# A change to a kernel

A Trainium2 kernel in raw Bass. Each change is traced through the code before it is run; then its result is given, and at the end why.

## The inputs

From the reference program:

~~~python
kernel_name = 'mk_perceiver_d2_seqx_r2_5acb4f'
~~~

The reference program's inputs, by name, type and shape:

~~~text
x: float32 [32, 32, 512]
ctx_1024: float32 [32, 257, 512]
L0_xattn_Wq: float32 [512, 512]
L0_xattn_bq: float32 [512]
L0_xattn_Wk: float32 [512, 512]
L0_xattn_bk: float32 [512]
L0_xattn_Wv: float32 [512, 512]
L0_xattn_bv: float32 [512]
L0_xattn_Wo: float32 [512, 512]
L0_xattn_bo: float32 [512]
L0_attn_Wq: float32 [512, 512]
L0_attn_Wk: float32 [512, 512]
L0_attn_Wv: float32 [512, 512]
L0_attn_gate_w: float32 [512, 512]
L0_attn_gate_b: float32 [512]
L0_attn_p_w: float32 [512, 512]
L0_attn_p_b: float32 [512]
L0_attn_out_w: float32 [512, 512]
L0_attn_out_b: float32 [512]
L0_attn_clock_w: float32 [512, 16]
L0_attn_clock_b: float32 [16]
L0_attn_ln1_g: float32 [512]
L0_attn_ln1_b: float32 [512]
L0_attn_ln2_g: float32 [512]
L0_attn_ln2_b: float32 [512]
L0_attn_mlp_w1: float32 [512, 2048]
L0_attn_mlp_b1: float32 [2048]
L0_attn_mlp_w2: float32 [2048, 512]
L0_attn_mlp_b2: float32 [512]
L0_ffn_Wg: float32 [512, 2048]
L0_ffn_bg: float32 [2048]
L0_ffn_Wu: float32 [512, 2048]
L0_ffn_bu: float32 [2048]
L0_ffn_Wd: float32 [2048, 512]
L0_ffn_bd: float32 [512]
L0_ffn_Wq: float32 [512, 512]
L0_ffn_keys: float32 [4, 64, 2, 64]
L0_ffn_down_embed: float32 [2048, 512]
L0_ffn_up_embed: float32 [2048, 512]
L1_xattn_ln_g: float32 [512]
L1_xattn_ln_b: float32 [512]
L1_xattn_Wq: float32 [512, 1024]
L1_xattn_Wkv: float32 [512, 2048]
L1_xattn_Wm: float32 [512, 1024]
L1_xattn_Wo: float32 [1024, 512]
L1_xattn_bo: float32 [512]
L1_attn_A: float32 [128]
L1_attn_Wb: float32 [512, 128]
L1_attn_bb: float32 [128]
L1_attn_Wc: float32 [128, 512]
L1_attn_bc: float32 [512]
L1_attn_Wd: float32 [512, 512]
L1_attn_bd: float32 [512]
L1_attn_Wdelta: float32 [512, 128]
L1_attn_bdelta: float32 [128]
L1_ffn_fast_b: float32 [16, 16]
L1_ffn_w_fc: float32 [2048, 512]
L1_ffn_w_proj: float32 [512, 2048]
L1_ffn_u: float32 [2048, 16]
L1_ffn_v: float32 [16, 512]
L1_ffn_gate: float32 []
~~~

## The kernel

This version passes the check below. Parts that the changes do not touch are left out, as marked.

~~~python
import numpy as np
import concourse.bass as bass
from concourse import mybir
from contextlib import ExitStack
B, L, D = 32, 32, 512
N = B * L
M = 257
KT_ = D // 128
TT = N // 128
C2 = N // 512
F = 2048
NQ = F // 512
# ... lines 13 to 15 left out
INNER = HD1 * H1
# ... lines 17 to 20 left out
GROUPS = [(w, half) for w in ("dk", "dv", "dq") for half in range(2)]
EARLY = (0, 1, 2, 3, 5)
EPS = 1e-5
def constant_tables():
# ... lines 25 to 30 left out
    base = np.where(np.arange(32)[None, :] < 17, np.cos(ang), np.sin(ang))
# ... lines 32 to 58 left out
TABLE_AT, at = {}, 0
# ... lines 60 to 68 left out
COLUMN_AT, at = {}, 0
# ... lines 70 to 73 left out
def perceiver(nc, dram, out):
# ... lines 75 to 80 left out
    with ctx:
        def sb(name, shape, dt=f32):
            return ctx.enter_context(nc.sbuf_tensor(name, shape, dt))
        def sem(name):
            return ctx.enter_context(nc.semaphore(name))
        consts = sb("consts", [128, TABLE_COLS])
        cols = sb("cols", [128, COLUMN_COLS])
        def tab(name, rows=128):
            a, n = TABLE_AT[name]
            return consts[0:rows, a:a + n]
# ... lines 91 to 93 left out
        XT = sb("XT", [128, 4, N])
        small = sb("small", [128, 64])
        moments = sb("moments", [128, 96])
        scales = sb("scales", [128, 80])
# ... lines 98 to 103 stand in the diff
                return until_last.enter_context(nc.sbuf_tensor(name, shape, f32))
            Y = shared("Y", [128, 4, N])
            XN = shared("XN", [128, 4, N])
            H = shared("H", [128, 2, 4, N])
            arena = shared("arena", [128, 6, 4, 512])
            RN = 18048
            R = shared("R", [128, RN])
# ... lines 111 to 114 left out
        with ExitStack() as until_last:
            def part(name, shape):
                return until_last.enter_context(nc.sbuf_tensor(name, shape, f32r))
# ... lines 118 to 121 left out
            piece_high = part("piece_high", [128, PIECES, 4, 128])
            piece_low = part("piece_low", [128, PIECES, 4, 128])
            xn_high, xn_low = part("xn_high", [128, 4, N]), part("xn_low", [128, 4, N])
        with ExitStack() as until_last:
            def shared_r(name, shape):
                return until_last.enter_context(nc.sbuf_tensor(name, shape, f32r))
            over(10240)
# ... lines 129 to 136 stand in the diff
            over(1192)
            cth = shared_r("cth", [128, 4, 2, 256])
# ... lines 139 to 147 left out
        dx_low = y_low
# ... lines 149 to 159 left out
        with ExitStack() as until_last:
# ... lines 161 to 163 left out
            rank_eq, count_eq = small_ints("rank_eq", [128, 256, 8]), small_ints("count_eq", [128, 128, 8])
            iota8, rank8 = small_ints("iota8", [128, 64, 8]), small_ints("rank8", [128, 1, 8])
# ... lines 166 to 171 stand in the diff
            got, at = {}, 0
            for name, shape in spec:
                n = int(np.prod(shape))
                ap = base[:, at:at + n]
                if len(shape) == 2:
                    ap = ap.rearrange("p (a b) -> p a b", a=shape[0])
                elif len(shape) == 3:
                    ap = ap.rearrange("p (a b c) -> p a b c", a=shape[0], b=shape[1])
                got[name] = ap
                at += n
            assert at <= limit, (at, limit)
            return got
        banks = [ctx.enter_context(nc.psum_tensor(f"bank{i}", [128, 512], f32)) for i in range(8)]
        act_bank_full, act_bank_free = sem("act_bank_full"), sem("act_bank_free")
        dve_bank_full, dve_bank_free = sem("dve_bank_full"), sem("dve_bank_free")
        slot_full = [sem(f"slot_full{i}") for i in range(6)]
        spilled = [sem(f"spilled{i}") for i in range(2)]
# ... lines 189 to 194 stand in the diff
        in_small = sem("in_small")
        xn_tile = sem("xn_tile")
        a_std, a_var = sem("a_std"), sem("a_var")
        cx_ready, top_ready, topexp_ready = sem("cx_ready"), sem("top_ready"), sem("topexp_ready")
        w_ready, w_stored, m_loaded, mt_ready, m_zero = (sem("w_ready"), sem("w_stored"), sem("m_loaded"),
                                                         sem("mt_ready"), sem("m_zero"))
        n_var, n_std = sem("n_var"), sem("n_std")
        out_stored = sem("out_stored")
        S = {n: sem(n) for n in (
            "b_ckln", "b_clock", "b_gsp", "b_gcs", "b_gcp", "b_pdif", "b_pexp", "b_sq", "b_rn", "b_cos",
            "a_khi", "a_qhi", "a_whi", "a_wlo", "a_chi", "a_clo", "a_nm", "a_xn", "a_ahi", "a_ctx", "c_topin", "c_topexp", "c_p", "c_kb", "c_fac", "c_ee", "c_mul", "c_y", "c_wq",
            "w_high", "w_low", "x_high", "x_low", "h_high", "h_low",
            "d_self", "d_zero", "d_max", "d_ct", "d_chi", "d_clo", "d_whi", "d_wlo", "d_last",
            "d_lhi", "d_llo", "d_xhi", "d_xlo", "d_phi", "d_plo", "d_kv",
            "e_a", "e_sp", "e_cum", "e_exp", "e_hh", "e_wd", "e_wdb", "f_abs", "f_rs", "f_round", "f_tern",
            "f_vhi", "f_vlo", "f_yhi", "f_hi", "f_q", "f_lo", "f_zhi", "n_plain")}
        class Units:
            def __init__(self, banks):
                self.banks, self.at, self.n = banks, {}, 0
# ... lines 214 to 218 left out
        UA, UV = Units(banks[0:4]), Units(banks[4:8])
# ... lines 220 to 268 left out
        for g_, (w, half) in enumerate(GROUPS):
            plan((w, half), rows4(PROJ[w][0], 0, PROJ[w][1] + 512 * half), g_ % 2)
        for half in range(2):
            plan(("dw", half), rows4("L1_xattn_Wo", 512 * half), half)
        dp_used = {}
        piece_used = {}
        released = {}
        def W(name):
            return arena[:, slot_of[name], :, :]
# ... lines 278 to 288 left out
        NS = region([("st", (TT, 6)), ("mv", (TT, 2)), ("std", (1, TT)), ("std1", (1, TT)), ("ratio", (1, TT)), ("warm", (1, 1))],
                    base=moments, limit=96)
        RB = region([("v", (8, 16, 33)), ("ot", (4, N)), ("reset", (1, N)), ("ck", (1, N)), ("p", (4, 256)), ("p2", (1, N)),
                     ("out", (8, 128)), ("rg", (1, N)), ("cw", (4, 16)), ("t", (2, N)), ("pm", (1, 32)), ("lg", (1, N))])
        RC = region([("sim", (8, 512)), ("kb", (4, 128)), ("Tx", (8, PH, 32)), ("Ex", (8, PH, 32)), ("Ry", (8, PH, 64)),
# ... lines 294 to 297 left out
        RT = RC
        CWQ = XN[:, 2:4].rearrange("p a b -> p (a b)").rearrange("p (k n) -> p k n", k=4)
# ... lines 300 to 316 stand in the diff
        EE = [RC["sim"][:, 0:4].rearrange("p t n -> p (t n)"), RC["sim"][:, 4:8].rearrange("p t n -> p (t n)"),
              RC["s"].rearrange("p t n -> p (t n)")]
        ct = H[:, 0, 0:2, :].rearrange("p k (b m) -> p (k b m)", b=2).rearrange("p (k b m) -> p k b m", k=4, b=2)
        ct_first = arena[:, 3, :, :].rearrange("p k (b m) -> p k b m", b=2)
        def batch_keys(bb):
            keys = kts[bb // 2 % 2].rearrange("p o i m -> p o (i m)")
            return keys[:, :, 289 * (bb % 2):289 * (bb % 2) + 289]
# ... lines 324 to 330 stand in the diff
        RF = region([("z", (1, N)), ("z2", (1, N)), ("r", (4, 512))])
        vT = R[:, 9216:9280].rearrange("p (k n) -> p k n", k=4)
        u_raw, u_row, proj_row = R[:, 14568:16616], R[:, 16616:17128], R[:, 17128:17640]
        sum_in = [R[:, 14656:15168], arena[:, 2:4, :, :].rearrange("p s a b -> p (s a b)")[:, 3472:3984]]
        SCALE = region([("sums", (2, 16)), ("total", (1, 4)), ("s", (1, 20)), ("rs", (1, 20))], base=scales, limit=80)
# ... lines 336 to 367 left out
        def normed(eng, l, c):
            eng.wait_ge(act_bank_free, UA.at[("feat", l, c, 3)] + 1)
# ... lines 370 to 375 left out
        def tl(t):
            return slice(128 * t, 128 * t + 128)
        block = ctx.enter_context(nc.Block())
        @block.tensor
        def _(pe):
            stage = [0]
            mm = nc.tensor.matmul
# ... lines 383 to 387 left out
            def open_act(key):
                u = UA.new(key)
                if u >= 4:
                    pe.wait_ge(act_bank_free, u - 3)
                return UA.banks[u % 4]
            def open_dve(key):
                u = UV.new(key)
                if u >= 4:
                    pe.wait_ge(dve_bank_free, u - 3)
                return UV.banks[u % 4]
            def on_act(key):
                pe.wait_ge(act_bank_free, UA.at[key] + 1)
            def on_dve(key):
                pe.wait_ge(dve_bank_free, UV.at[key] + 1)
# ... lines 402 to 665 left out
            def split_linear(b, name, o, high, low, c, new=False):
                n = piece_no[(name, o)]
                pe.wait_ge(S["w_low"], n + 1)
                for k in range(4):
                    if new:
                        pe.wait_ge(S["x_low"], 4 * c + k + 1)
                    wh, wl = piece_high[:, n % PIECES, k, :], piece_low[:, n % PIECES, k, :]
# ... lines 673 to 728 left out
            def factors_in(n):
# ... lines 730 to 733 left out
                linear(b[:, :], W(("ce", j)), tl(t % 4), Y, ch(t // 4)).then_inc(act_bank_full, 1)
# ... lines 735 to 743 left out
            def factors_out(n):
# ... lines 745 to 756 left out
                else:
                    linear(b[:, :], W(("cf", j)), tl(t % 4), SJ[j % 3], ch(t // 4)).then_inc(dve_bank_full, 1)
# ... lines 759 to 780 left out
            def memory(pr, units):
                pe.wait_ge(S["d_clo"], pr + 1)
                for o in units:
                    b = open_dve(("mem", pr, o)) if o in (2, 3) else open_act(("mem", pr, o))
                    for k in range(4):
                        wh, wl = wmh[:, o // 4, k, tl(o % 4)], wml[:, o // 4, k, tl(o % 4)]
                        for n_, (w_, c_) in enumerate(((wh, cth), (wh, ctl), (wl, cth))):
                            last = mm(b[:, :].rearrange("p (a c) -> p a c", a=2), w_, c_[:, k, :, :],
                                      start=(k == 0 and n_ == 0), stop=(k == 3 and n_ == 2))
                    last.then_inc(dve_bank_full if o in (2, 3) else act_bank_full, 1)
            def last_memory():
                on_act(("mrow", 1))
                b = open_act("m256")
                for o in range(OT1):
                    last = nc.tensor.transpose(b[:, 32 * o:32 * o + 32], last_rows[0:32, tl(o)], tab("ident", 32)[:, 0:32])
# ... lines 796 to 801 stand in the diff
                        for o in range(4):
                            n = 4 * g_ + o
# ... lines 804 to 817 stand in the diff
                        b = open_dve(("vt", bb, blk, half))
                        for o in range(4):
                            last = nc.tensor.transpose(b[:, tl(o)], kts[bb // 2 % 2][:, 4 * half + o, bb % 2, 128 * blk:128 * blk + 128],
                                                       tab("ident"))
# ... lines 822 to 845 left out
                        last = nc.tensor.transpose(b[:, tl(g)], probs(bb, g, 128 * blk, 128), tab("ident"))
# ... lines 847 to 852 left out
            def weighted(bb):
# ... lines 854 to 856 left out
                def part(lhs, rhs, first, row, stop):
                    for g in range(4):
                        for c in range(4):
                            a = 128 * (4 * (g // 2) + c) + 64 * (g % 2)
                            last = mm(b[32 * c:32 * c + 32, 64 * g:64 * g + 64], lhs[:, 128 * g + 32 * c:128 * g + 32 * c + 32],
                                      rhs[:, a:a + 64], start=(first and g == 0), stop=stop, tile_position=(row, 32 * c),
                                      skip_group_check=True)
# ... lines 864 to 870 stand in the diff
            pe.wait_ge(S["d_wlo"], 2)
# ... lines 872 to 874 left out
            pe.wait_ge(S["d_llo"], 1)
            for h in range(2):
                b = open_act(("mrow", h))
# ... lines 878 to 891 left out
            for pr in range(PAIRS):
# ... lines 893 to 899 left out
                pe.wait_ge(S["d_self"], pr + 1)
# ... lines 901 to 904 left out
                    out_rows(pr - 1)
# ... lines 906 to 916 stand in the diff
                prob_blocks(b0)
# ... lines 918 to 965 left out
            def ed_then(b, o, c):
                mm(b[:, :], RE["wc"][:, 0, tl(o)], RE["hh"][:, 0, ch(c)], start=False, stop=True).then_inc(dve_bank_full, 1)
# ... lines 968 to 991 left out
            def low_rank_mix(c):
                on_act(("z", c))
                b = open_act(("z2", c))
                mm(b[0:LR, :], FB, RF["z"][0:16, 0, ch(c)], start=True, stop=True).then_inc(act_bank_full, 1)
# ... lines 996 to 1051 left out
        def _(act):
            end_stage, step = common(act, act_step)
            fn = nc.scalar.activation
            def unit(key):
                u = UA.at[key]
                act.wait_ge(act_bank_full, u + 1)
                return UA.banks[u % 4]
            def copy_out(dst, src):
                fn(dst, src, ACT.Copy).then_inc(act_bank_free, 1)
# ... lines 1061 to 1297 left out
            def hidden_high(u):
                j, o, c = u // 8, u // 2 % 4, u % 2
                vrow(("cu", j, o, c))
                fn(hid_high[:, o, ch(c)], RC["s"][:, u % 4, :], ACT.Copy).then_inc(S["h_high"], 1)
            for j in range(NQ):
                for o in range(4):
                    for c in range(C2):
# ... lines 1305 to 1310 left out
                        fn(RC["s"][:, u % 4, :], b[:, :], ACT.Silu, bias=col("L0_ffn_bg", 4 * j + o)
                           ).then_inc(act_bank_free, 1)
# ... lines 1313 to 1327 left out
            def hidden(j, t):
                b = unit(("ce", j, t))
                fn(SJ[j % 3][:, t % 4, ch(t // 4)], b[:, :], ACT.Silu).then_inc(act_bank_free, 1)
# ... lines 1331 to 1333 left out
            act.wait_ge(dve_bank_full, UV.at[("cd", 3, C2 - 1, 3)] + 1)
# ... lines 1335 to 1337 left out
            for n in range(4, TT * NQ):
# ... lines 1339 to 1343 left out
                elif j < NQ:
                    if j >= 3 and t == 0:
                        act.wait_ge(dve_bank_full, UV.at[("cf", j - 3, TT - 1)] + 1)
                    hidden(j, t)
            act.wait_ge(S["d_last"], 16)
            fn(last_high[:, :, :], last_raw, ACT.Copy).then_inc(S["d_lhi"], 1)
            act.wait_ge(dve_bank_full, UV.at[("cf", 1, TT - 1)] + 1)
            for h in range(2):
                act.wait_ge(slot_full[slot_of[("dm", h)]], 16 * load_no[("dm", h)])
                fn(wmh[:, h], W(("dm", h)), ACT.Copy).then_inc(S["d_whi"], 1)
# ... lines 1354 to 1356 left out
            fn(cth[:, :, :, :], ct_first, ACT.Copy).then_inc(S["d_chi"], 1)
            features(3, 0)
            end_stage()
            def split_high(pr):
                act.wait_ge(S["d_ct"], 32 * (pr + 1))
                act.wait_ge(act_bank_full, UA.at[("mem", pr - 1, OT1 - 1)] + 1)
                fn(cth[:, :, :, :], ct, ACT.Copy).then_inc(S["d_chi"], 1)
# ... lines 1364 to 1378 stand in the diff
                    b = unit(("sc", bb, g))
                    act.wait_ge(S["d_max"], 2 * bb + g // 2 + 1)
# ... lines 1381 to 1387 stand in the diff
                b = unit(("ot", pr))
                at_ = 64 * (pr % (CB // 2))
                copy_out(OUT1[:, :, at_:at_ + 64].rearrange("p o (i q) -> p i o q", i=2),
                         b[:, :].rearrange("p (i o q) -> p i o q", i=2, o=8))
            deviations(3, 1)
            fn(dx_high[:, :, ch(0)], XN[:, :, ch(0)], ACT.Copy).then_inc(S["d_xhi"], 1)
# ... lines 1394 to 1396 left out
            for c, more in ((1, (7,)),):
                features(3, c)
                normed(act, 3, c)
                fn(dx_high[:, :, ch(c)], XN[:, :, ch(c)], ACT.Copy).then_inc(S["d_xhi"], 1)
                memory(0, more)
            for h in range(2):
# ... lines 1403 to 1419 stand in the diff
            for pr in range(PAIRS):
# ... lines 1421 to 1438 left out
            act.wait_ge(act_bank_free, UA.at[("lt", 4, 3)] + 1)
# ... lines 1440 to 1443 left out
            fn(small[:, 34:35], small[:, 33:34], ACT.Ln, bias=tab("one")).then_inc(S["e_a"], 1)
# ... lines 1445 to 1447 left out
            for c in range(C2):
# ... lines 1449 to 1451 left out
                fn(RE["z"][:, 0, ch(c)], b[:, :], ACT.Identity, bias=col("L1_attn_bdelta")).then_inc(act_bank_free, 1)
            act.wait_ge(act_bank_free, UA.at[("dl", C2 - 1)] + 1)
# ... lines 1454 to 1463 left out
            fn(v_parts[:, 0], vT, ACT.Copy).then_inc(S["f_vhi"], 1)
            for n in range(2, 4):
                ternary(n)
            def inputs(c):
                for k in range(4):
                    fn(Yh[:, k, ch(c)], unit(("feat", 5, c, k))[:, :], ACT.Copy).then_inc(S["f_yhi"], 1)
# ... lines 1470 to 1473 left out
            def low_rank_mix(c):
                fn(Z2[:, ch(c)], unit(("z2", c))[0:LR, :], ACT.Copy, scale=col("gate", 0, LR)).then_inc(S["f_zhi"], 1)
# ... lines 1476 to 1478 left out
            act.wait_ge(act_bank_free, UA.at[("z2", 0)] + 1)
            def f_up(j, c, outs=range(4)):
                if j:
                    act.wait_ge(dve_bank_full, UV.at[("fp", j - 1, c, 3)] + 1)
                for o in outs:
# ... lines 1484 to 1487 left out
                    fn(RF["r"][:, n % 4, :], b[:, :], ACT.Relu, scale=SCALE["s"][:, 0, 4 * j + o:4 * j + o + 1]
                       ).then_inc(act_bank_free, 1)
                    act.wait_ge(act_bank_free, UA.at[("ff", j, c, o)] + 1)
# ... lines 1491 to 1493 left out
            act.wait_ge(act_bank_free, UA.at[("feat", 5, 1, 3)] + 1)
# ... lines 1495 to 1510 left out
        def _(dve):
            end_stage, step = common(dve, dve_step)
            v = nc.vector
            def unit(key):
                u = UV.at[key]
                dve.wait_ge(dve_bank_full, u + 1)
                return UV.banks[u % 4]
# ... lines 1518 to 1905 left out
            def weigh(j, t):
# ... lines 1907 to 1909 left out
                v.tensor_tensor(x, b[:, :].rearrange("p (e n) -> p e n", e=4), x, ALU.mult).then_inc(dve_bank_free, 1)
# ... lines 1911 to 1915 left out
            for j in range(NQ):
                for o in range(4):
                    for c in range(C2):
# ... lines 1919 to 1924 left out
                        v.scalar_tensor_tensor(RC["s"][:, u % 4, :], b[:, :], col("L0_ffn_bu", 4 * j + o), RC["s"][:, u % 4, :],
                                               ALU.add, ALU.mult).then_inc(dve_bank_free, 1)
# ... lines 1927 to 1949 left out
            def from_factors(n):
                j, t = n // TT, n % TT
                if n >= STEPS - 4:
                    b = unit(("cf", j, t))
                    v.tensor_tensor(XT[:, :, tl(t)], b[:, :].rearrange("p (o n) -> p o n", o=4), XT[:, :, tl(t)], ALU.add
                                    ).then_inc(dve_bank_free, 1)
                else:
                    add_to_stream(("cf", j, t), t % 4, t // 4)
            def memory_low(h):
                dve.wait_ge(S["d_whi"], h + 1)
                v.tensor_tensor(wml[:, h], W(("dm", h)), wmh[:, h].bitcast(f32), ALU.subtract).then_inc(S["d_wlo"], 1)
# ... lines 1961 to 1970 left out
            dve.wait_ge(S["d_lhi"], 1)
            v.tensor_tensor(last_low[:, :, :], last_raw, last_high[:, :, :].bitcast(f32), ALU.subtract).then_inc(S["d_llo"], 1)
# ... lines 1973 to 1978 left out
            v.tensor_tensor(ctl[:, :, :, :], ct_first, cth[:, :, :, :].bitcast(f32), ALU.subtract).then_inc(S["d_clo"], 1)
            end_stage()
            memory_low(1)
            def split_low(pr):
                dve.wait_ge(S["d_chi"], pr + 1)
                v.tensor_tensor(ctl[:, :, :, :], ct, cth[:, :, :, :].bitcast(f32), ALU.subtract
                                ).then_inc(S["d_clo"], 1)
# ... lines 1986 to 1993 stand in the diff
                        b = unit(("vt", bb, blk, half))
                        v.tensor_copy(RD["vt"][:, 2 * (bb % 2) + blk, 512 * half:512 * half + 512], b[:, :]).then_inc(dve_bank_free, 1)
            def maxima(bb):
                for half in range(2):
                    x = 16 + 4 * (bb % 2) + 2 * half
                    for par in range(2):
                        u = UA.at[("sc", bb, 2 * half + par)]
# ... lines 2001 to 2004 left out
            def memory(pr):
# ... lines 2006 to 2012 stand in the diff
                v.tensor_tensor(RDx["aot"][:, i, :].rearrange("p (g d) -> p g d", g=4),
                                b[:, 0:256].rearrange("p (g d) -> p g d", g=4),
                                small[:, 24 + 4 * i:28 + 4 * i].unsqueeze(2).to_broadcast([128, 4, 64]), ALU.mult
                                ).then_inc(dve_bank_free, 1)
            def output(cc):
                for o in range(4):
                    x = XT[:, o, cs(cc)]
                    v.scalar_tensor_tensor(x, unit(("dw", cc, o))[:, 0:CT], col("L1_xattn_bo", o), x, ALU.add, ALU.add
                                           ).then_inc(dve_bank_free, 1)
# ... lines 2022 to 2025 left out
            for c in range(C2):
                dve.wait_ge(S["d_xhi"], c + 1)
                v.tensor_tensor(dx_low[:, :, ch(c)], XN[:, :, ch(c)], dx_high[:, :, ch(c)].bitcast(f32), ALU.subtract
                                ).then_inc(S["d_xlo"], 1)
# ... lines 2030 to 2034 left out
            for pr in range(PAIRS):
# ... lines 2036 to 2038 left out
                values(b1)
# ... lines 2040 to 2048 stand in the diff
                    for blk in range(2):
                        v.tensor_copy(RD["pt"][:, 2 * (bb % 2) + blk, :], unit(("prT", bb, blk))[:, :]).then_inc(dve_bank_free, 1)
                v.tensor_copy(RDx["ptail"][:, 0, :], unit(("ptail", pr))[:, :]).then_inc(dve_bank_free, 1)
                if pr + 2 < PAIRS:
                    split_low(pr + 2)
                elif pr == PAIRS - 1:
# ... lines 2055 to 2079 left out
            def rounded_up(n, j):
                row = unit(("rs", j))
                def factors():
                    at_ = slice(512 * j, 512 * j + 512)
                    dve.wait_ge(in_small, 112)
                    v.tensor_tensor(u_row[0:LR], u_raw[0:LR, at_], row[0:LR, :], ALU.mult).then_inc(dve_bank_free, 1)
# ... lines 2086 to 2090 left out
            v.tensor_copy(proj_row, unit(("rs", "p"))[:, :]).then_inc(dve_bank_free, 1)
# ... lines 2092 to 2105 left out
            for c in range(C2):
                b = unit(("bb", c))
                v.scalar_tensor_tensor(bbar[:, ch(c)], b[:, :], col("L1_attn_bb"), dl[:, ch(c)], ALU.add, ALU.mult
                                       ).then_inc(dve_bank_free, 1)
# ... lines 2110 to 2116 left out
            dve.wait_ge(dve_bank_free, UV.at[("bb", C2 - 1)] + 1)
# ... lines 2118 to 2123 left out
            v.tensor_tensor(v_parts[:, 1], vT, v_parts[:, 0].bitcast(f32), ALU.subtract).then_inc(S["f_vlo"], 1)
# ... lines 2125 to 2132 left out
            def inputs_low(c):
                if c:
                    on_act(("ff", 0, 0, 2))
                for k in range(4):
                    dve.wait_ge(S["f_yhi"], 4 * c + k + 1)
                    b = UA.banks[UA.at[("feat", 5, c, k)] % 4]
                    v.tensor_tensor(Yl[:, k, ch(c)], b[:, :], Yh[:, k, ch(c)].bitcast(f32), ALU.subtract).then_inc(act_bank_free, 1)
# ... lines 2140 to 2142 left out
            def low_rank(c):
                dve.wait_ge(S["f_zhi"], c + 1)
                v.scalar_tensor_tensor(Z2[32:48, ch(c)], UA.banks[UA.at[("z2", c)] % 4][32:48, :],
                                       cols[32:48, COLUMN_AT["gate"]:COLUMN_AT["gate"] + 1], Z2[32:48, ch(c)].bitcast(f32),
                                       ALU.mult, ALU.subtract).then_inc(act_bank_free, 1)
# ... lines 2148 to 2153 left out
            def f_add(j, c):
                for o in range(4):
                    x = XT[:, o, ch(c)]
                    v.scalar_tensor_tensor(x, unit(("fp", j, c, o))[:, :], SCALE["s"][:, 0, 16 + o:17 + o], x, ALU.mult, ALU.add
                                           ).then_inc(dve_bank_free, 1)
# ... lines 2159 to 2177 left out
        def _(pool):
# ... lines 2179 to 2185 left out
            pool.wait_ge(dve_bank_full, UV.at[("cu", NQ - 1, 3, C2 - 1)] + 1)
            pool.wait_ge(S["h_low"], 32 + 8 * NQ)
            for c in range(C2):
                for k in range(4):
                    g.tensor_tensor(Y[:, k, ch(c)], y_high[:, k, ch(c)].bitcast(f32), y_low[:, k, ch(c)].bitcast(f32), ALU.add
# ... lines 2191 to 2214 stand in the diff
            for n in range(8 * NQ):
                pool.wait_ge(S["f_hi"], n + 1)
# ... lines 2217 to 2219 left out
        def _(sp):
# ... lines 2221 to 2231 left out
            sp.dma_start(ctm, dram["ctx32"]).then_inc(in_ctx32, 16)
            sp.dma_start(consts[:, :], dram["tables"]).then_inc(in_consts, 16)
            sp.dma_start(cols[:, :], dram["columns"]).then_inc(in_consts, 16)
            sp.dma_start(xtm, dram["x_tokens"]).then_inc(in_xtm, 16)
            for i in range(2):
                sp.dma_start(RA["bias"][:, i, :], dram["first_bias"][i:i + 1, :].to_broadcast([128, D])).then_inc(in_small, 16)
            load(0)
            load(1)
            sp.wait_ge(dve_bank_full, UV.at[("ldk", TT - 1)] + 1)
            sp.wait_ge(act_bank_full, UA.at[("ldk", TT - 2)] + 1)
            sp.dma_start(ctxT32[:, :, :], dram["ctx32T"]).then_inc(S["a_ctx"], 16)
            load(2)
            load(3)
            sp.dma_start(XT[:, :, :], dram["xT"].rearrange("(k p) n -> p k n", p=128)).then_inc(in_xT, 16)
# ... lines 2246 to 2253 left out
            for b4 in range(4):
                sp.dma_start(RA["m"][32 * b4:32 * b4 + 32, :, 32 * b4:32 * b4 + 32], skew[b4]).then_inc(m_loaded, 16)
# ... lines 2256 to 2261 left out
            sp.dma_start(RB["cw"], dram["L0_attn_clock_w"].rearrange("(k p) n -> p k n", p=128)).then_inc(in_small, 16)
# ... lines 2263 to 2271 left out
            sp.dma_start(RC["kb"], dram["key_blocks"]).then_inc(S["c_kb"], 16)
            sp.dma_start(last_raw, dram["ctx_lastT"].rearrange("(k p) b -> p k b", p=128)).then_inc(S["d_last"], 16)
# ... lines 2274 to 2276 left out
                load(i)
            two = dram["ctxT"].rearrange("(k p) (b m) -> p k b m", p=128, m=M)
# ... lines 2279 to 2291 stand in the diff
                             ).then_inc(q_full[pr % 2], 16)
            load(D_FIRST)
# ... lines 2294 to 2299 left out
            load_ct(1, ct)
            at_ = D_FIRST + 4
# ... lines 2302 to 2312 stand in the diff
            def load_sums(n):
                if n >= 2:
                    sp.wait_ge(S["f_abs"], n - 1)
                i = n % 16
                src = dram["w_fc"][128 * i:128 * i + 128, :] if n < 16 else \
                    dram["w_proj"][128 * (i // 4):128 * (i // 4) + 128, 512 * (i % 4):512 * (i % 4) + 512]
# ... lines 2319 to 2332 left out
            sp.wait_ge(dve_bank_full, UV.at[("mem", PAIRS - 1, 3)] + 1)
            sp.dma_start(e_delta_b, dram["L1_delta_b"].rearrange("(k p) n -> p k n", p=128)).then_inc(S["e_wdb"], 16)
# ... lines 2335 to 2340 left out
            sp.dma_start(u_raw[0:LR, :], dram["uT"]).then_inc(in_small, 16)
            sp.dma_start(RE["wc"][:, 0, :], dram["L1_attn_Wc"]).then_inc(in_small, 16)
            sp.dma_start(vT, dram["vT"].rearrange("(k p) n -> p k n", p=128)).then_inc(in_small, 16)
            sp.dma_start(FB, dram["fast_bT"]).then_inc(in_small, 16)
# ... lines 2345 to 2347 left out
            for c in range(C2):
                for o in range(4):
                    sp.wait_ge(dve_bank_free, UV.at[("fp", NQ - 1, c, o)] + 1)
# ... lines 2351 to 2383 left out
    for part in range(2):
# ... lines 2385 to 2399 left out
    return got
# ... lines 2401 to 2412 stand in the diff
    return np.ascontiguousarray(r.results[0]["out_xT"].T).reshape(B, L, D)
~~~

## The check

Each version is built for the chip and then run in the instruction-level simulator with its race detector on. The run must end, and the outputs must be finite and agree with the reference within bounds. A version can fail by a data race, a semaphore race, a deadlock, NaN or inf, wrong values, a read of memory that it has not written, or a refusal by the build. The simulator fills memory that was never written with NaN and refuses most reads of bytes that still belong to an earlier tile.

## Change 1, to the kernel above

~~~diff
--- before.py
+++ after.py
@@ -98,6 +98,7 @@
         f32r = mybir.dt.float32r
         last_high, last_low = sb("last_high", [128, 4, 32], f32r), sb("last_low", [128, 4, 32], f32r)
         last_raw = tab("rot").rearrange("p (k b) -> p k b", k=4)
+        dp_high_odd, dp_low_odd = sb("dp_high_odd", [128, 4, 4, 128], f32r), sb("dp_low_odd", [128, 4, 4, 128], f32r)
         PIECES = 8
         with ExitStack() as until_last:
             def shared(name, shape):
@@ -129,8 +130,8 @@
             ctl = shared_r("ctl", [128, 4, 2, 256])
             wmh = shared_r("wmh", [128, 2, 4, 512])
             over(2 * 2048)
-            dp_high = shared_r("dp_high", [128, 4, 4, 128])
-            dp_low = shared_r("dp_low", [128, 4, 4, 128])
+            dp_high_even = shared_r("dp_high_even", [128, 4, 4, 128])
+            dp_low_even = shared_r("dp_low_even", [128, 4, 4, 128])
             wml = shared_r("wml", [128, 2, 4, 512])
             over(10304)
             dx_high = shared_r("dx_high", [128, 4, N])
@@ -166,6 +167,7 @@
             keys8, counts8 = small_ints("keys8", [128, 2 * PH, 8]), small_ints("counts8", [128, PH, 8])
         rank_eq, count_eq, iota8, rank8, keys8, counts8 = (x[:, :, :] for x in (rank_eq, count_eq, iota8, rank8, keys8, counts8))
         Yh, Yl = sb("Yh", [128, 4, N], f32r), sb("Yl", [128, 4, N], f32r)
+        dp_high, dp_low = [dp_high_even, dp_high_odd], [dp_low_even, dp_low_odd]
         Hh, Hl = sb("Hh", [128, 4, N], f32r), sb("Hl", [128, 4, N], f32r)
         tern_up, tern_down = sb("tern_up", [128, 2, 4, 512], f32r), sb("tern_down", [128, 16, 512], f32r)
         def region(spec, base=R, limit=RN):
@@ -189,6 +191,8 @@
         q_full = [sem(f"q_full{i}") for i in range(2)]
         raw_full = [sem(f"raw_full{i}") for i in range(8)]
         sums_full = [sem(f"sums_full{i}") for i in range(2)]
+        tail_full = [sem(f"tail_full{i}") for i in range(2)]
+        last_stored = sem("last_stored")
         stage_done = sem("stage_done")
         act_step, dve_step, pool_step = sem("act_step"), sem("dve_step"), sem("pool_step")
         in_consts, in_xT, in_xtm, in_ctx32 = sem("in_consts"), sem("in_xT"), sem("in_xtm"), sem("in_ctx32")
@@ -300,17 +304,20 @@
         hid_raw = R[:, 16384:16384 + 1024].rearrange("p (i n) -> p i n", i=2)
         SJ = [H[:, 0], H[:, 1], XN]
         R2 = R[:, 10304:14400]
-        RD = region([("tail", (8, 128)), ("vtail", (1, 1024)), ("pt", (4, 512))], base=R2, limit=4096)
+        RD = region([("vtail", (2, 1024)), ("pt", (4, 512))], base=R2, limit=4096)
         RD["vt"] = Y[:, :, :]
         kts = [R[:, 5152 * i:5152 * i + 5152].rearrange("p (o i m) -> p o i m", o=8, i=2) for i in range(2)]
         last_rows = R[:, 9248:10272]
         RDm = region([("m256", (8, 32))], base=R[:, 14400:15592], limit=1192)
-        RDa = region([("p", (4, 612)), ("kv", (2, 8, 64))], base=arena[:, 2:4, :, :].rearrange("p s a b -> p (s a b)"), limit=4096)
+        RDa = region([("p", (4, 612)), ("k", (2, 8, 64))], base=arena[:, 2:4, :, :].rearrange("p s a b -> p (s a b)"), limit=4096)
         XNf = XN[:, :, :].rearrange("p a b -> p (a b)")
         RDx = region([("o", (8, CT)), ("q", (2, 8, 64)), ("ptail", (1, 512)), ("aot", (2, 256))], base=XNf, limit=4096)
         OUT1 = RDx["o"]
         stage_out = [R[:, 5152:5152 + 4096].rearrange("p (b o t) -> p b o t", b=PAIRS, o=4),
                      XNf.rearrange("p (b o t) -> p b o t", b=PAIRS, o=4)]
+        stage_rows = [R[:, 5152:5152 + 4096].rearrange("p (t n) -> p t n", t=TT), XNf.rearrange("p (t n) -> p t n", t=TT)]
+        def stored_groups(g):
+            return sum(16 * (4 if GROUPS[i][0] == "dv" else 1) for i in range(g % 2, g, 2))
         norms = H[:, 0, 2, 0:128]
         gate_buf, p_buf = [H[:, 1, 0, :], H[:, 1, 3, :]], [H[:, 1, 1, :], RB["p2"][:, 0, :]]
         first_out = [RB["lg"][:, 0, :], gate_buf[0], p_buf[0], H[:, 1, 2, :]]
@@ -324,7 +331,6 @@
         def probs(bb, g, a, n):
             at_ = 320 * (bb % 2) + (a + 33 if bb % 2 else a)
             return RDa["p"][:, g, at_:at_ + n]
-        tail = RD["tail"].rearrange("p o (i m) -> p o i m", i=2)
         RE = region([("dl", (1, N)), ("bb", (1, N)), ("z", (2, N)), ("t", (2, N)), ("reset", (1, N)), ("hh", (1, N)),
                      ("wc", (1, 512))])
         RE["sh"] = R[:, 13544:13544 + N].rearrange("p (b l) -> p b l", l=L)
@@ -796,6 +802,18 @@
                 last.then_inc(act_bank_full, 1)
             def projections():
                 for g_, (w, half) in enumerate(GROUPS):
+                    high, low = dp_high[g_ % 2], dp_low[g_ % 2]
+                    if w == "dv":
+                        pe.wait_ge(S["d_plo"], 4 * g_ + 4)
+                        for t in range(TT):
+                            b = open_act((w, half, t % 4, t // 4))
+                            for k in range(4):
+                                for i, (x_, w_) in enumerate(((dx_high, high), (dx_low, high), (dx_high, low))):
+                                    last = mm(b[:, :].rearrange("p (o n) -> p o n", o=4), x_[:, k, tl(t)], w_[:, :, k, :],
+                                              start=(k == 0 and i == 0), stop=(k == 3 and i == 2))
+                            last.then_inc(act_bank_full, 1)
+                        dp_used[g_] = (act_bank_full, UA.n)
+                        continue
                     for c in range(C2):
                         if g_ == 0:
                             pe.wait_ge(S["d_xlo"], c + 1)
@@ -804,14 +822,13 @@
                             pe.wait_ge(S["d_plo"], n + 1)
                             b = open_act((w, half, o, c))
                             for k in range(4):
-                                wh, wl = dp_high[:, o, k, :], dp_low[:, o, k, :]
+                                wh, wl = high[:, o, k, :], low[:, o, k, :]
                                 for i, (w_, x_) in enumerate(((wh, dx_high), (wh, dx_low), (wl, dx_high))):
                                     last = mm(b[:, :], w_, x_[:, k, ch(c)], start=(k == 0 and i == 0), stop=(k == 3 and i == 2))
                             last.then_inc(act_bank_full, 1)
-                            if c == C2 - 1:
-                                dp_used[n] = (act_bank_full, UA.n)
-                            elif n == 1:
+                            if c == 0 and n == 1:
                                 last_memory()
+                    dp_used[g_] = (act_bank_full, UA.n)
             def value_blocks(bb):
                 for blk in range(2):
                     for half in range(2):
@@ -864,7 +881,9 @@
                     return last
                 part(RD["pt"][:, 2 * i], RD["vt"][:, 2 * i], True, 0, False)
                 part(RD["pt"][:, 2 * i + 1], RD["vt"][:, 2 * i + 1], False, 0, False)
-                part(RDx["ptail"][64 * i:64 * i + 33, 0], RD["vtail"][64 * i:64 * i + 33, 0], False, 64 * i, True
+                if i == 0:
+                    pe.wait_ge(tail_full[bb // 2 % 2], 32 * (bb // 4 + 1))
+                part(RDx["ptail"][64 * i:64 * i + 33, 0], RD["vtail"][64 * i:64 * i + 33, bb // 2 % 2], False, 64 * i, True
                      ).then_inc(dve_bank_full, 1)
             pe.wait_ge(S["d_wlo"], 1)
             memory(0, range(4))
@@ -906,11 +925,6 @@
                 value_blocks(b1)
                 attention_scores(b1)
                 fill(2, 3)
-                for half in range(2):
-                    b = open_dve(("vtail", pr, half))
-                    for o in range(4):
-                        last = nc.tensor.transpose(b[:, tl(o)], RD["tail"][:, 4 * half + o, :], tab("ident"))
-                    last.then_inc(dve_bank_full, 1)
                 if pr and pr % (CB // 2) == 0:
                     on_act(("ot", pr - 1))
                     output(pr // (CB // 2) - 1)
@@ -1364,15 +1378,16 @@
             def memory(pr, units):
                 for o in units:
                     if pr == 1:
-                        act.wait_ge(spilled[0], 16 * len(GROUPS) // 2)
+                        act.wait_ge(spilled[0], stored_groups(len(GROUPS)))
+                        act.wait_ge(last_stored, 16)
                     copy_out(kts[pr % 2][:, o, :, 0:256], unit(("mem", pr, o))[:, :].rearrange("p (i m) -> p i m", i=2))
             def d_piece_high(n):
                 if n < 4 * len(GROUPS):
                     name = GROUPS[n // 4]
-                    if n >= 4:
-                        act.wait_ge(*dp_used[n - 4])
+                    if n >= 8:
+                        act.wait_ge(*dp_used[n // 4 - 2])
                     act.wait_ge(slot_full[slot_of[name]], 16 * load_no[name])
-                    fn(dp_high[:, n % 4], W(name)[:, :, tl(n % 4)], ACT.Copy).then_inc(S["d_phi"], 1)
+                    fn(dp_high[n // 4 % 2][:, n % 4], W(name)[:, :, tl(n % 4)], ACT.Copy).then_inc(S["d_phi"], 1)
             def exponentials(bb):
                 for g in range(4):
                     x = 4 * (bb % 2) + g
@@ -1381,7 +1396,7 @@
                     if bb >= 2:
                         act.wait_ge(dve_bank_full, UV.at[("ptail", bb // 2 - 1)] + 1)
                     else:
-                        act.wait_ge(S["d_zero"], 2)
+                        act.wait_ge(S["d_zero"], 1)
                     fn(RDa["p"][:, g, 320 * (bb % 2):320 * (bb % 2) + 289], b[:, 0:289], ACT.Exp, bias=small[:, 16 + x:17 + x], scale=HD1 ** -0.5,
                        accum_out=small[:, 24 + x:25 + x]).then_inc(act_bank_free, 1)
             def out_rows(pr):
@@ -1403,17 +1418,20 @@
                 copy_out(last_rows[0:32, ch(h)], unit(("mrow", h))[0:32, :])
             for g_, (w, half) in enumerate(GROUPS):
                 if g_ >= 2:
-                    act.wait_ge(spilled[g_ % 2], 16 * (g_ // 2))
+                    act.wait_ge(spilled[g_ % 2], stored_groups(g_))
                 elif g_ == 1:
                     act.wait_ge(S["d_xlo"], C2)
                 for c in range(C2):
                     for o in range(4):
-                        copy_out(stage_out[g_ % 2][:, 8 * c:8 * c + 8, o, :],
-                                 unit((w, half, o, c))[:, :].rearrange("p (b t) -> p b t", t=64))
-                        if c == C2 - 1:
+                        b = unit((w, half, o, c))
+                        if w == "dv":
+                            copy_out(stage_rows[g_ % 2][:, 4 * c + o, :], b[:, :])
+                        else:
+                            copy_out(stage_out[g_ % 2][:, 8 * c:8 * c + 8, o, :], b[:, :].rearrange("p (b t) -> p b t", t=64))
+                        if (c, o) == (0, 1) and g_ == 0:
+                            copy_out(RDm["m256"], unit("m256")[:, 0:256].rearrange("p (o b) -> p o b", o=8))
+                        if c == 0:
                             d_piece_high(4 * g_ + o + 4)
-                        elif 4 * g_ + o == 1:
-                            copy_out(RDm["m256"], unit("m256")[:, 0:256].rearrange("p (o b) -> p o b", o=8))
                 if g_ == 0:
                     split_high(1)
             memory(1, [o for o in EARLY if o not in (2, 3)])
@@ -1986,8 +2004,8 @@
             def d_piece_low(n):
                 if n < 4 * len(GROUPS):
                     dve.wait_ge(S["d_phi"], n + 1)
-                    v.tensor_tensor(dp_low[:, n % 4], W(GROUPS[n // 4])[:, :, tl(n % 4)], dp_high[:, n % 4].bitcast(f32),
-                                    ALU.subtract).then_inc(S["d_plo"], 1)
+                    v.tensor_tensor(dp_low[n // 4 % 2][:, n % 4], W(GROUPS[n // 4])[:, :, tl(n % 4)],
+                                    dp_high[n // 4 % 2][:, n % 4].bitcast(f32), ALU.subtract).then_inc(S["d_plo"], 1)
             def values(bb):
                 for blk in range(2):
                     for half in range(2):
@@ -2006,7 +2024,8 @@
                 for o in (2, 3):
                     b = unit(("mem", pr, o))
                     if pr == 1:
-                        dve.wait_ge(spilled[0], 16 * len(GROUPS) // 2)
+                        dve.wait_ge(spilled[0], stored_groups(len(GROUPS)))
+                        dve.wait_ge(last_stored, 16)
                     v.tensor_copy(kts[pr % 2][:, o, :, 0:256], b[:, :].rearrange("p (i m) -> p i m", i=2)).then_inc(dve_bank_free, 1)
             def weighted(bb):
                 b, i = unit(("pv", bb)), bb % 2
@@ -2040,9 +2059,6 @@
                 maxima(b1)
                 if pr and pr + 1 < PAIRS:
                     memory(pr + 1)
-                for half in range(2):
-                    v.tensor_copy(RD["vtail"][:, 0, 512 * half:512 * half + 512], unit(("vtail", pr, half))[:, :]
-                                  ).then_inc(dve_bank_free, 1)
                 if pr and pr % (CB // 2) == 0:
                     output(pr // (CB // 2) - 1)
                 for bb in (b0, b1):
@@ -2191,24 +2207,19 @@
                                     ).then_inc(S["c_y"], 1)
             end_stage()
             pool.wait_ge(act_bank_full, UA.at[("dq", 1, 3, C2 - 1)] + 1)
-            g.memset(RD["tail"], 0.0).then_inc(S["d_zero"], 1)
             g.memset(RDa["p"], 0.0).then_inc(S["d_zero"], 1)
-            pool.wait_ge(S["d_zero"], 2)
             pool.wait_ge(act_bank_free, UA.at["m256"] + 1)
             for pr in range(PAIRS):
-                pool.wait_ge(S["d_kv"], 32 * (pr + 1))
+                pool.wait_ge(S["d_kv"], 16 * (pr + 1))
                 if pr == 1:
-                    pool.wait_ge(spilled[0], 16 * len(GROUPS) // 2)
+                    pool.wait_ge(spilled[0], stored_groups(len(GROUPS)))
+                    pool.wait_ge(last_stored, 16)
                 elif pr >= 2:
                     pool.wait_ge(act_bank_full, UA.at[("sc", 2 * (pr - 2) + 1, 3)] + 1)
-                if pr:
-                    pool.wait_ge(dve_bank_full, UV.at[("vtail", pr - 1, 1)] + 1)
                 last_key = RDm["m256"][:, :, 2 * pr:2 * pr + 2].unsqueeze(3)
                 own = kts[pr % 2].rearrange("p o i m -> p o (i m)")[:, :, 256:322].rearrange("p o (i m) -> p o i m", i=2)
                 g.tensor_copy(own[:, :, :, 0:1], last_key)
-                g.tensor_copy(tail[:, :, :, 0:1], last_key)
-                g.tensor_copy(own[:, :, :, 1:33], RDa["kv"][:, 0].rearrange("p o (i t) -> p o i t", i=2))
-                g.tensor_copy(tail[:, :, :, 1:33], RDa["kv"][:, 1].rearrange("p o (i t) -> p o i t", i=2)
+                g.tensor_copy(own[:, :, :, 1:33], RDa["k"][:, pr % 2].rearrange("p o (i t) -> p o i t", i=2)
                               ).then_inc(S["d_self"], 1)
             end_stage()
             end_stage()
@@ -2279,13 +2290,15 @@
             def load_ct(pr, dst):
                 for i in range(2):
                     sp.dma_start(dst[:, :, i, :], two[:, :, 2 * pr + i, 0:256]).then_inc(S["d_ct"], 16)
-            spill = dram["spill"]
+            spill, value_rows = dram["spill"], dram["value_rows"]
             def load_pair(pr):
-                if pr:
-                    sp.wait_ge(S["d_self"], pr)
-                for w in range(2):
-                    sp.dma_start(RDa["kv"][:, w].rearrange("p (g o) t -> p g (o t)", g=2), spill[2 * w:2 * w + 2, pr].rearrange("g p n -> p g n")
-                                 ).then_inc(S["d_kv"], 16)
+                if pr >= 2:
+                    sp.wait_ge(S["d_self"], pr - 1)
+                    sp.wait_ge(dve_bank_full, UV.at[("pv", 2 * (pr - 2) + 1)] + 1)
+                sp.dma_start(RDa["k"][:, pr % 2].rearrange("p (g o) t -> p g (o t)", g=2), spill[0:2, pr].rearrange("g p n -> p g n")
+                             ).then_inc(S["d_kv"], 16)
+                for i in range(2):
+                    sp.dma_start(RD["vtail"][64 * i:64 * i + 33, pr % 2], value_rows[2 * pr + i]).then_inc(tail_full[pr % 2], 16)
                 if pr >= 2:
                     sp.wait_ge(act_bank_full, UA.at[("sc", 2 * (pr - 2) + 1, 3)] + 1)
                 sp.dma_start(RDx["q"][:, pr % 2].rearrange("p (g o) t -> p g (o t)", g=2), spill[4:6, pr].rearrange("g p n -> p g n")
@@ -2302,11 +2315,21 @@
             for g_, name in enumerate(GROUPS):
                 load(at_ + g_)
                 w, half = name
+                if g_ == 0:
+                    sp.wait_ge(act_bank_free, UA.at[("mrow", 1)] + 1)
+                    sp.dma_start(value_rows[:, 0, :], last_rows[0:32, :]).then_inc(last_stored, 16)
                 sp.wait_ge(act_bank_free, UA.at[(w, half, 3, C2 - 1)] + 1)
-                sp.dma_start(spill[g_].rearrange("b p n -> p b n"), stage_out[g_ % 2].rearrange("p b o t -> p b (o t)")
-                             ).then_inc(spilled[g_ % 2], 16)
+                if w == "dv":
+                    by_quarter = value_rows.rearrange("(t b) m n -> b m t n", b=4)
+                    for b4 in range(4):
+                        sp.dma_start(by_quarter[b4, 1:33, :, 512 * half:512 * half + 512], stage_rows[g_ % 2][32 * b4:32 * b4 + 32]
+                                     ).then_inc(spilled[g_ % 2], 16)
+                else:
+                    sp.dma_start(spill[g_].rearrange("b p n -> p b n"), stage_out[g_ % 2].rearrange("p b o t -> p b (o t)")
+                                 ).then_inc(spilled[g_ % 2], 16)
             for i in range(2):
-                sp.wait_ge(spilled[i], 16 * len(GROUPS) // 2)
+                sp.wait_ge(spilled[i], stored_groups(len(GROUPS) + i))
+            sp.wait_ge(last_stored, 16)
             sp.wait_ge(S["d_plo"], 4 * len(GROUPS))
             sp.wait_ge(act_bank_full, UA.at[("dq", 1, 3, C2 - 1)] + 1)
             load_pair(0)
@@ -2401,12 +2424,13 @@
 def kernel(**inputs):
     import concourse.bacc as _bacc
     from concourse.bass_utils import run_bass_kernel_spmd as _run
-    nc = _bacc.Bacc("TRN2", target_bir_lowering=False, num_devices=1)
+    nc = _bacc.Bacc("TRN2", target_bir_lowering=False, num_devices=1, dynamic_dma_scratch_size=1024)
     arrays = layouts(inputs)
     f32 = mybir.dt.float32
     dram = {k: nc.dram_tensor(f"in_{k}", v.shape, f32, kind="ExternalInput").ap() for k, v in arrays.items()}
     dram["scratch"] = nc.dram_tensor("scratch", (32, 2048), f32).ap()
     dram["spill"] = nc.dram_tensor("spill", (len(GROUPS), PAIRS, 128, 256), f32).ap()
+    dram["value_rows"] = nc.dram_tensor("value_rows", (B, 33, INNER), f32).ap()
     out = nc.dram_tensor("out_xT", (D, N), f32, kind="ExternalOutput").ap()
     perceiver(nc, dram, out)
     r = _run(nc, [{f"in_{k}": v for k, v in arrays.items()}], core_ids=[0])
~~~

### Trace

1. Hunks in order.
- New SBUF `dp_high_odd`, `dp_low_odd` (8192 bytes per partition each); the shared pair becomes `_even`, and both become lists by group parity.
- New semaphores `tail_full[2]`, `last_stored`.
- `RD` loses `tail` and its `vtail` is doubled; `RDa["kv"]` becomes `k`, indexed by pair parity; `stage_rows` and `stored_groups` are new.
- PE: "dv" groups come out token-major; `dp_used` goes by group; the vtail transposes go; `weighted` waits on `tail_full`.
- ACT: spill counts, piece timing, `d_zero` 1, `stage_rows`.
- DVE: parity pieces, vtail copies removed.
- Pool: tail memset and copies removed, `d_kv` at 16 per pair.
- SP: `load_pair` reworked, last rows and values stored to DRAM `value_rows`.
- Builder: `dynamic_dma_scratch_size=1024`.

2. Space. The new tiles add 16384 bytes per partition. The Trainium skill's SBUF page puts the DMA-descriptor scratch at 16 KiB; 1024 would return 15360 of that. Net growth is about 1 KiB, and the total cannot be formed because tile lines are left out. `RD` is 2048 + 2048 = 4096, exactly its limit, with `pt` still at 2048. `RDa` is 2448 + 1024 = 3472, unchanged, and `sum_in` still starts at 3472. `last_rows` (R 9248 to 10272) and `stage_rows[0]` (R 5152 to 9248) do not overlap.

3. Do the dv matmuls compute the right thing? Stationary `x_[:, k, tl(t)]` is 128 by 128, moving `w_[:, :, k, :]` is 128 by (4, 128), output 512 columns, one bank. The result is token by (o n). Keys `(w, half, t % 4, t // 4)` make t = 4c + o, which matches ACT's `stage_rows[g_ % 2][:, 4 * c + o, :]`. The three products high-high, low-high, high-low are the same set as before. This closes.

4. DRAM layout. Token 128t + 32·b4 + l belongs to batch 4t + b4. `by_quarter[b4, 1:33, :, 512 * half:...]` is 32 by 8 by 512, and so is `stage_rows[...][32 * b4:32 * b4 + 32]`. Row 0 gets `last_rows[0:32, :]`, the rows that the m256 transposes turn into `last_key`. So rows 0 to 32 have the order of `own`: last key, then 32 tokens. Every byte of each 33 by 1024 block is written, and `load_pair(0)` comes after `spilled` and `last_stored`.

5. Counts. `stored_groups`: g=2 gives 16, g=3 gives 16, g=4 gives 16 + 64 = 80, g=5 gives 80, g=6 gives 96 for index 0, g=7 gives 96 for index 1. The four value stores share one semaphore, but 80 is their full total together with the 16 of the key store before them, and group 4 cannot be staged or stored before 80. No later increment helps those waits.

6. Does moving the piece split to c == 0 deadlock on weights? At group 0 ACT needs "dk" half 1. SP's loop loads `at_ + g_` with `at_ = D_FIRST + 4`; six loads from there reach past the groups if two "dm" blocks and the first two groups precede them, which fits six groups followed by two "dw" loads. The plan lines are left out. On that reading group g+1's weights are issued before SP waits on group g−1's evacuation. For n=8, `dp_used[0]` is group 0's last matmul, ahead of group 1 on PE. PE's dv wait `4 * g_ + 4` is met by pieces made in group g−1. The m256 copy still follows unit (0,1), matching PE's open after o=1.

7. kts[1] covers R 5152 to 10304, over `stage_rows[0]` and `last_rows`. ACT, DVE and Pool at pair 1 all wait on `spilled[0]` 96 and `last_stored` 16. The new read of `last_rows` by DMA is therefore fenced. SP's read waits on `mrow` 1 freed, so its bytes are written.

8. vtail. Pair 0 loads into R2, which may lie under `dx_high`; SP first waits for the last dq matmul. Reuse at pair 2 waits for `("pv", 1)` full, so PE has read pair 0. `tail_full[parity]` takes 32 per use; PE waits `32 * (bb // 4 + 1)`: bb 0 gives 32, bb 2 gives 32 on the other semaphore, bb 4 gives 64. Pair 2's tail DMAs cannot be in flight while PE still waits for 32. This pair of semaphores is sound.

9. k buffer. WAR: pair 2 waits `d_self` 1, Pool's pair 0 copy, before refilling `k[0]`. That closes the bytes. The semaphore is another question: can `d_kv` ≥ 16 at Pool's pair 0 be met by anything but pair 0's DMA? Removed is
`if pr: sp.wait_ge(S["d_self"], pr)`,
which held pair 1's DMA until Pool had consumed pair 0. Its replacement begins at `pr >= 2`. So `load_pair(1)` has no wait of its own: SP issues pair 0's k DMA (+16 on `d_kv`), two tails, a q, and then pair 1's k DMA, also +16 on the same `d_kv`.

10. Run it. Pool waits `16 * (0 + 1)` = 16. With both k DMAs in flight, 9 increments of pair 0 and 7 of pair 1 make 16, and Pool reads `k[0]` partly unlanded. The Trainium skill's DMA page says exactly this of two DMAs in flight sharing one semaphore, and that completion is not FIFO per issuing engine. Issue on one SP queue thus gives no order between these increments.

11. Middle trip: pair 2's k DMA waits `d_self` 1 and pair 0's pv. Neither says pair 1's k landed; Pool's pair 1 wait of 32 can be filled by pair 2's increments. At pair 3, `d_self` 2 shows Pool passed pair 1, but pair 2 may be outstanding likewise. The call sites of `load_pair(1)` and later are left out; a wait there could order pair 1 behind pair 0, but the printed function has none. `q_full` and `tail_full`, with the same double buffering, are split by parity; `d_kv` is not.

12. Remaining. `d_zero` is now one increment and ACT waits for 1. Pool's wait of 2 guarded the tail writes that are gone. DVE's vtail units leave with PE's opens, so the bank counts stay matched on the printed lines. `probs` and `ptail` are untouched.

13. Weighing. The arithmetic, layouts and other counts close. The open fault is `d_kv`: two buffers in flight on one counter with a wait at an intermediate value, from the first pair on. Whether values go wrong depends on timing, but the unordered increments are there in every run unless a left-out SP wait separates the calls. The forecast is a semaphore race, with a small space risk behind it.

Verdict before the run: it fails with a semaphore race (chance of passing: 24 in 100).

### Result

The version failed with a semaphore race.

~~~text
SemaphoreRace: Pool (I-20083) waits for semaphore $200 d_kv >= 16, which can be met by SP (I-20365) (incremented it to 16) and also by SP (I-20372) (incremented it to 32): on hardware the wait may pass after either.
~~~

## Trying a fix

Steps 9 to 11 found this: Pool's `d_kv` >= 16 is pair 0's wait, and the SP increments to 16 and 32 are the k loads of pairs 0 and 1. One semaphore per buffer, as `tail_full` has, separates them and keeps the double buffering.

~~~diff
--- before.py
+++ after.py
@@ -210,5 +210,5 @@
             "w_high", "w_low", "x_high", "x_low", "h_high", "h_low",
             "d_self", "d_zero", "d_max", "d_ct", "d_chi", "d_clo", "d_whi", "d_wlo", "d_last",
-            "d_lhi", "d_llo", "d_xhi", "d_xlo", "d_phi", "d_plo", "d_kv",
+            "d_lhi", "d_llo", "d_xhi", "d_xlo", "d_phi", "d_plo", "d_kv0", "d_kv1",
             "e_a", "e_sp", "e_cum", "e_exp", "e_hh", "e_wd", "e_wdb", "f_abs", "f_rs", "f_round", "f_tern",
             "f_vhi", "f_vlo", "f_yhi", "f_hi", "f_q", "f_lo", "f_zhi", "n_plain")}
@@ -2211,5 +2211,5 @@
             pool.wait_ge(act_bank_free, UA.at["m256"] + 1)
             for pr in range(PAIRS):
-                pool.wait_ge(S["d_kv"], 16 * (pr + 1))
+                pool.wait_ge(S[f"d_kv{pr % 2}"], 16 * (pr // 2 + 1))
                 if pr == 1:
                     pool.wait_ge(spilled[0], stored_groups(len(GROUPS)))
@@ -2297,5 +2297,5 @@
                     sp.wait_ge(dve_bank_full, UV.at[("pv", 2 * (pr - 2) + 1)] + 1)
                 sp.dma_start(RDa["k"][:, pr % 2].rearrange("p (g o) t -> p g (o t)", g=2), spill[0:2, pr].rearrange("g p n -> p g n")
-                             ).then_inc(S["d_kv"], 16)
+                             ).then_inc(S[f"d_kv{pr % 2}"], 16)
                 for i in range(2):
                     sp.dma_start(RD["vtail"][64 * i:64 * i + 33, pr % 2], value_rows[2 * pr + i]).then_inc(tail_full[pr % 2], 16)
~~~

Pairs 0 and 1 now count on different semaphores. Pair 2's k load waits for `d_self` 1, which Pool raises after its pair 0 wait, and pair 3's waits for `d_self` 2, so each later increment follows the wait it could have met. One more semaphore is used. The risks are a left-out line that still names `d_kv` and a second fault behind this one, such as an ordering that the removed vtail units gave; both seem less likely than a pass. Chance of passing: 80 in 100.

The patched version passed the check.

The run confirms that one semaphore per buffer removes the race and that nothing else in the change fails the check; the patched version was not run on a chip. The patch cures the fault. It adds no wait, so pair 1's key load may still overlap Pool's work on pair 0, and it gives up nothing of the change except one more semaphore. `tail_full` and `q_full` were already split this way.

## Why change 1 failed

Before the change, `if pr: sp.wait_ge(S["d_self"], pr)` put each later load's increment after Pool's wait for the pair before, so one counter was enough. The Trainium skill's DMA page gives the rule: a DMA runs on up to 16 engines that finish independently, and the semaphore counts them, so two DMAs in flight on one semaphore can fill a count together. On a chip Pool could copy keys not yet landed; that page reports such stale reads on trn2.

The trace in hindsight. The forecast before the first run was right, and steps 9 and 10 decided it. Step 11 left the call sites of `load_pair` open because they are left out; the failing result settles that nothing there orders pair 1's increments behind Pool's wait, or behind pair 0's increments. Step 6 rested on left-out plan lines, and its arithmetic on them is a guess; the patched version, which leaves those lines alone, passed, so no deadlock follows in the check. The space doubt of steps 2 and 13 is settled as far as the check goes, since the patched version was built.

To carry over. When a DMA target becomes double-buffered and the wait between loads is relaxed, check that each later load's increments on a shared semaphore are still ordered after the wait for the earlier load, or after the earlier load's own increments. Where neither holds, a partial count from each of two DMAs in flight can meet one wait. One semaphore per buffer restores the order, provided that the reload of a buffer comes after the wait for its previous load.
